# A change to a kernel

A Trainium2 kernel in raw Bass. Each change is traced through the code before it is run; then its result is given, and at the end why.

## The inputs

From the reference program:

~~~python
kernel_name = 'mk_cond_resid_d2_seqx_r8_648957'
_drawn_inputs = setup_inputs
def setup_inputs(seed: int=0):
    np.random.seed(seed)
    _w = jnp.asarray
    def _rec_inputs():
        import jax
        import jax.numpy as jnp
        _rk = jax.random.key(seed)
        x = -7.109e-05 + 0.9999 * jax.random.normal(jax.random.fold_in(_rk, 1), (64, 32, 512), jnp.float32)
        _lenS = 32 - jax.random.randint(jax.random.fold_in(_rk, 7), (64,), 0, max(1, 32 // 4) + 1, jnp.int32)
        _lenS2 = 32 - jax.random.randint(jax.random.fold_in(_rk, 8), (64,), 0, max(1, 32 // 4) + 1, jnp.int32)
        itok_B_0_15 = jax.random.randint(jax.random.fold_in(_rk, 11), (64,), 0, 16, jnp.int32)
        itok_B_0_23 = jax.random.randint(jax.random.fold_in(_rk, 12), (64,), 0, 24, jnp.int32)
        return (x, itok_B_0_15, itok_B_0_23)
    x, itok_B_0_15, itok_B_0_23 = _rec_inputs()
    def _L0_cond_setup():
        import jax, jax.numpy as jnp
        import numpy as np
        B, C, T = (64, 32, 512)
        S, D = (16, 32)
        key = jax.random.key(seed)
        k1, k2, k3 = jax.random.split(key, 3)
        x = jax.random.normal(k1, (B, C, T), dtype=jnp.float32)
        condition = jax.random.randint(k2, (B,), 0, S, dtype=jnp.int64)
        bound = float(np.sqrt(6.0 / C))
        weights = jax.random.uniform(k3, (S, C, D), dtype=jnp.float32, minval=-bound, maxval=bound)
        return {'x': x, 'condition': condition, 'weights': weights}
    _L0_cond_all = _L0_cond_setup()
    _L0_cond_in = {k: v for k, v in _L0_cond_all.items() if k in ('weights',)}
    del _L0_cond_all
    def _L1_cond_setup():
        import jax, jax.numpy as jnp
        import numpy as np
        R = 16
        ALPHA = 32
        SCALING = ALPHA / R
        SLOTS = 32
        IN_F = 512
        OUT_F = 512
        B, T = (8, 128)
        key = jax.random.key(seed)
        k1, k2, k3, k4, k5, k6 = jax.random.split(key, 6)
        x = jax.random.normal(k1, (B, T, IN_F), dtype=jnp.float32)
        adapter_mapping = jax.random.randint(k2, (B,), 0, SLOTS, dtype=jnp.int32)
        W = jax.random.normal(k3, (OUT_F, IN_F), dtype=jnp.float32) * 0.02
        b = jax.random.normal(k4, (OUT_F,), dtype=jnp.float32) * 0.02
        lora_As = jax.random.normal(k5, (SLOTS, IN_F, R), dtype=jnp.float32) * 0.02
        lora_Bs = jax.random.normal(k6, (SLOTS, R, OUT_F), dtype=jnp.float32) * 0.02
        return {'x': x, 'adapter_mapping': adapter_mapping, 'W': W, 'b': b, 'lora_As': lora_As, 'lora_Bs': lora_Bs}
    _L1_cond_all = _L1_cond_setup()
    _L1_cond_in = {k: v for k, v in _L1_cond_all.items() if k in ('W', 'b', 'lora_As', 'lora_Bs')}
    del _L1_cond_all
    return {'x': x, 'itok_B_0_15': itok_B_0_15, 'itok_B_0_23': itok_B_0_23, 'L0_cond_weights': _L0_cond_in['weights'], 'L1_cond_W': _L1_cond_in['W'], 'L1_cond_b': _L1_cond_in['b'], 'L1_cond_lora_As': _L1_cond_in['lora_As'], 'L1_cond_lora_Bs': _L1_cond_in['lora_Bs']}
def setup_inputs(seed=0):
    import zlib
    import numpy as np
    out = dict(_drawn_inputs(seed))
    spreads = {}
    factors = {'L1_cond_b': 5.712}
    for name, (base, spread) in spreads.items():
        noise = np.random.default_rng([zlib.crc32(name.encode()), seed]).standard_normal(out[name].shape)
        drawn = base * np.exp(spread * noise) if base else spread * noise
        out[name] = jnp.asarray(drawn.astype(out[name].dtype))
    for name, factor in factors.items():
        out[name] = (out[name] * factor).astype(out[name].dtype)
    return out
~~~

## The kernel

This version passes the check below.

~~~python
from contextlib import ExitStack
import concourse.bass as bass
from concourse import mybir
F32 = mybir.dt.float32
F32R = mybir.dt.float32r
BF16 = mybir.dt.bfloat16
I32 = mybir.dt.int32
U32 = mybir.dt.uint32
ALU = mybir.AluOpType
P = 128
ALPHA = 32
def lora_residual_program(nc, first, xt, ids_row, ids_of_p, w0, bias, lora_a, lora_b, out):
    _, SLOTS_1ST, O = first.shape
    KC = SLOTS_1ST - 2
    TILES = xt.shape[0] + 2
    C, S0, _ = w0.shape
    SLOTS, _, _, R = lora_a.shape
    T = KC * P
    J = P // C
    JR = J * R
    B = TILES * J
    SCALING = float(ALPHA // R)
    WARM_UP = 10
    NX = 3
    NA = 3
    NB = 3
    X0, W_AT, X1 = 0, 1, 1 + KC
    HALF = O // 2
    HJ = J // 2
    AC = HJ * R
    NW = AC + HALF
    WROW = AC + HALF + 2 * AC
    A_AT = (0, AC + HALF)
    MOV = (0, AC)
    H_PS = (0, HALF)
    Z_PS = (AC, 0)
    LAST = TILES - 1
    assert C == 32 and 2 * R == 32 and J == 4 and O == T == 512 and TILES % 2 == 0
    out_rows = out.rearrange("b c t -> (b c) t")
    with ExitStack() as ctx:
        def sb(name, shape, dt):
            return ctx.enter_context(nc.sbuf_tensor(name, shape, dt))
        def sem(name):
            return ctx.enter_context(nc.semaphore(name))
        ident = sb("ident", [P, P], F32)
        own_mask = sb("own_mask", [P, P], F32)
        own_mask0 = sb("own_mask0", [JR, J, C], F32)
        zeros = sb("zeros", [P, P], BF16)
        scratch = sb("scratch", [P, 1], F32)
        ids_sb = sb("ids_sb", [1, 2 * B], I32)
        ids_p_sb = sb("ids_p_sb", [P, TILES + 1], I32)
        r_of_p = sb("r_of_p", [P, 1], F32)
        b_index = sb("b_index", [P, TILES], U32)
        b_index_slot = [sb(f"b_index_slot{s}", [P, 1], U32) for s in range(NB)]
        w0_raw = sb("w0_raw", [C, S0, C], F32)
        m_raw = [sb(f"m_raw{s}", [P, P], F32) for s in range(2)]
        m_hi = [sb(f"m_hi{s}", [P, P], F32R) for s in range(2)]
        m_lo = [sb(f"m_lo{s}", [P, P], F32R) for s in range(2)]
        first_sb = sb("first_sb", [P, KC + 2, O], F32)
        wa = sb("wa", [P, KC, 2, 2, WROW], F32R)
        a_raw = [sb(f"a_raw{s}", [P, J, KC, R], F32) for s in range(NA)]
        a0_sb = sb("a0_sb", [P, KC, JR], F32)
        bias_sb = sb("bias_sb", [P, O], F32)
        b_raw = [sb(f"b_raw{s}", [P, O], F32) for s in range(NB)]
        b_hi = [sb(f"b_hi{s}", [P, O], F32R) for s in range(2)]
        b_lo = [sb(f"b_lo{s}", [P, O], F32R) for s in range(2)]
        x_raw = [sb(f"x_raw{n}", [P, KC, P], F32) for n in range(NX)]
        x_hi = [sb(f"x_hi{s}", [P, KC, P], F32R) for s in range(2)]
        x_lo = [sb(f"x_lo{s}", [P, KC, P], F32R) for s in range(2)]
        h_split = [sb(f"h_split{s}", [P, J, 2, R], F32R) for s in range(2)]
        ht_sb = [sb(f"ht_sb{s}", [P, P], F32R) for s in range(2)]
        ht0_sb = sb("ht0_sb", [JR, P], F32)
        z_hi = [sb(f"z_hi{s}", [P, O], F32R) for s in range(2)]
        z_lo = [sb(f"z_lo{s}", [P, O], F32R) for s in range(2)]
        y_sb = [sb(f"y_sb{s}", [P, O], F32) for s in range(2)]
        z_ps = [ctx.enter_context(nc.psum_tensor(f"z_ps{s}", [P, 2, 512], F32)) for s in range(2)]
        y_ps = [ctx.enter_context(nc.psum_tensor(f"y_ps{s}", [P, 512], F32)) for s in range(2)]
        y_last = ctx.enter_context(nc.psum_tensor("y_last", [P, 512], F32))
        ht_ps = ctx.enter_context(nc.psum_tensor("ht_ps", [P, 512], F32))
        ids_loaded = sem("ids_loaded")
        ids_p_loaded = sem("ids_p_loaded")
        w0_loaded = sem("w0_loaded")
        bias_loaded = sem("bias_loaded")
        first_loaded = [sem(f"first_loaded{n}") for n in range(3)]
        x_loaded = [sem(f"x_loaded{n}") for n in range(NX)]
        a_loaded = [sem(f"a_loaded{s}") for s in range(NA)]
        b_gathered = [sem(f"b_gathered{s}") for s in range(NB)]
        y_stored = [sem(f"y_stored{s}") for s in range(2)]
        zeros_ready = sem("zeros_ready")
        ident_zero = sem("ident_zero")
        ident_ready = sem("ident_ready")
        mask_zero = sem("mask_zero")
        mask0_step = sem("mask0_step")
        mask_ready = sem("mask_ready")
        m_zero = sem("m_zero")
        r_ready = sem("r_ready")
        b_index_ready = sem("b_index_ready")
        b_index_copied = sem("b_index_copied")
        w0_plus_i = sem("w0_plus_i")
        m_raw_ready = sem("m_raw_ready")
        m_hi_ready = sem("m_hi_ready")
        w_plus_i = sem("w_plus_i")
        w_hi_ready = sem("w_hi_ready")
        w_ready = sem("w_ready")
        x_hi_ready = sem("x_hi_ready")
        x_ready = sem("x_ready")
        a_hi_ready = sem("a_hi_ready")
        a_ready = sem("a_ready")
        a0_ready = sem("a0_ready")
        b_hi_ready = sem("b_hi_ready")
        b_ready = sem("b_ready")
        m_ready = sem("m_ready")
        main_done = sem("main_done")
        h_hi_ready = sem("h_hi_ready")
        h_ready = sem("h_ready")
        ht_computed = sem("ht_computed")
        ht_ready = sem("ht_ready")
        lora_done = sem("lora_done")
        z_hi_ready = sem("z_hi_ready")
        z_ready = sem("z_ready")
        y_computed = sem("y_computed")
        y_ready = sem("y_ready")
        block = ctx.enter_context(nc.Block())
        def cols(half):
            return slice(half * HALF, (half + 1) * HALF)
        def x_of(u):
            if u < 2:
                return first_sb[:, (X0, X1)[u], :].rearrange("p (k r) -> p k r", k=KC)
            return x_raw[(u - 2) % NX][:, :, :]
        def w_raw(k):
            return first_sb[:, W_AT + k, :]
        def a_half(u, half):
            return a_raw[u % NA][:, half * HJ:(half + 1) * HJ, :, :].rearrange("p j k r -> p k j r")
        def a_place(u, half, lo):
            row, at = (0, A_AT[1] + half * AC) if u == LAST else (half, A_AT[u % 2])
            return wa[:, :, lo, row, at:at + AC].rearrange("p k (j r) -> p k j r", j=HJ)
        def h_of(u):
            if u == LAST:
                return z_ps[1][:, 0, HALF:HALF + 2 * AC].rearrange("p (a j r) -> p a j r", a=2, j=HJ)
            at = H_PS[u % 2]
            return z_ps[u % 2][:, :, at:at + AC].rearrange("p a (j r) -> p a j r", j=HJ)
        def h_part(u, e):
            return h_split[u % 2][:, :, e, :].rearrange("p (a j) r -> p a j r", a=2)
        def z_of(u, half):
            return z_ps[u % 2][:, half, Z_PS[u % 2]:Z_PS[u % 2] + HALF]
        def w_place(k, lo):
            return wa[:, k, lo, :, AC:AC + HALF]
        def w_whole(k):
            return w_raw(k).rearrange("p (a o) -> p a o", a=2)
        @block.sync
        def _(sp):
            adapters = [sp.alloc_register(f"adapter{j}") for j in range(J)]
            def load_first(n):
                at = slice(2 * n, 2 * n + 2)
                sp.dma_start(first_sb[:, at, :], first[:, at, :]).then_inc(first_loaded[n], 16)
            def load_x(u):
                if u >= 2 + NX:
                    sp.wait_ge(x_ready, u - NX)
                sp.dma_start(x_raw[(u - 2) % NX][:, :, :], xt[u - 2]).then_inc(x_loaded[(u - 2) % NX], 16)
            def load_a(u):
                if u == NA:
                    sp.wait_ge(a0_ready, 1)
                elif u > NA:
                    sp.wait_ge(a_ready, 2 * (u - NA))
                sp.load(adapters, ids_sb[0:1, u * J:(u + 1) * J])
                for j in range(J):
                    slot = sp.snap(adapters[j], min_val=0, max_val=SLOTS - 1)
                    sp.dma_start(a_raw[u % NA][:, j:j + 1, :, :].rearrange("p j k r -> p j (k r)"),
                                 lora_a[bass.ds(slot, 1)].rearrange("s p k r -> p s (k r)")
                                 ).then_inc(a_loaded[u % NA], 16)
            def store_y(u):
                sp.wait_ge(y_ready, u + 1)
                sp.dma_start(out_rows[u * P:(u + 1) * P, :], y_sb[u % 2][:, :]).then_inc(y_stored[u % 2], 16)
            for n in range(3):
                load_first(n)
            sp.wait_ge(ids_loaded, 16)
            load_a(1)
            load_x(2)
            sp.dma_start(w0_raw[:, :, :], w0).then_inc(w0_loaded, 16)
            load_a(2)
            load_x(3)
            sp.dma_start(bias_sb[:, :], bias.rearrange("(a o) -> a o", a=1).broadcast_to([P, O])
                         ).then_inc(bias_loaded, 16)
            load_x(4)
            for u in range(1, TILES):
                if u + 2 < TILES:
                    load_a(u + 2)
                if u + 4 < TILES:
                    load_x(u + 4)
                if u >= 2:
                    store_y(u - 2)
            store_y(LAST - 1)
            for half in range(2):
                sp.wait_ge(y_ready, LAST + 1 + half)
                sp.dma_start(out_rows[LAST * P:(LAST + 1) * P, cols(half)],
                             y_sb[LAST % 2][:, cols(half)]).then_inc(y_stored[LAST % 2], 16)
            sp.wait_ge(y_stored[0], 16 * (TILES // 2))
            sp.wait_ge(y_stored[1], 16 * (TILES // 2 + 1))
        @block.gpsimd
        def _(pool):
            pool.memset(ident[:, :], 0.0).then_inc(ident_zero, 1)
            for s in range(2):
                pool.memset(m_raw[s][:, :], 0.0).then_inc(m_zero, 1)
            pool.wait_ge(ident_zero, 1)
            pool.affine_select(out=ident[:, :], in_=ident[:, :], compare_op=ALU.not_equal, fill=1.0,
                               base=0, pattern=[[-1, P]], channel_multiplier=1).then_inc(ident_ready, 1)
            pool.memset(own_mask0[:, :, :], SCALING).then_inc(mask0_step, 1)
            pool.wait_ge(mask0_step, 1)
            pool.affine_select(out=own_mask0[:, :, :], in_=own_mask0[:, :, :], compare_op=ALU.is_ge, fill=0.0,
                               base=0, pattern=[[-R, J], [0, C]], channel_multiplier=1).then_inc(mask0_step, 1)
            pool.wait_ge(mask0_step, 2)
            pool.affine_select(out=own_mask0[:, :, :], in_=own_mask0[:, :, :], compare_op=ALU.is_ge, fill=0.0,
                               base=R - 1, pattern=[[R, J], [0, C]], channel_multiplier=-1).then_inc(mask0_step, 1)
            pool.wait_ge(ids_p_loaded, 16)
            pool.tensor_copy(r_of_p[:, :], ids_p_sb[:, TILES:TILES + 1]).then_inc(r_ready, 1)
            pool.wait_ge(r_ready, 1)
            pool.tensor_scalar(b_index[:, :], ids_p_sb[:, 0:TILES], float(R), r_of_p[:, 0:1],
                               ALU.mult, ALU.add).then_inc(b_index_ready, 1)
            pool.wait_ge(b_index_ready, 1)
            def gather_b(u):
                s = u % NB
                if u >= NB:
                    pool.wait_ge(b_gathered[s], 16 * (u // NB))
                if u == NB:
                    pool.wait_ge(lora_done, 2)
                elif u > NB:
                    pool.wait_ge(b_ready, u - NB)
                pool.tensor_copy(b_index_slot[s][:, :], b_index[:, u:u + 1]).then_inc(b_index_copied, 1)
                pool.wait_ge(b_index_copied, u + 1)
                pool.indirect_dma_start(
                    b_raw[s][:, :], None, lora_b.rearrange("s r o -> (s r) o"),
                    bass.IndirectOffsetOnAxis(ap=b_index_slot[s][:, 0:1], axis=0)).then_inc(b_gathered[s], 16)
            def split_m(u):
                s = u % 2
                pool.wait_ge(m_raw_ready, u + 1)
                if u >= 2:
                    pool.wait_ge(y_computed, u - 1)
                pool.tensor_copy(m_hi[s][:, :], m_raw[s][:, :]).then_inc(m_hi_ready, 1)
                pool.wait_ge(m_hi_ready, u + 1)
                pool.tensor_tensor(m_lo[s][:, :], m_raw[s][:, :], m_hi[s][:, :], ALU.subtract).then_inc(m_ready, 1)
            for u in range(NB):
                gather_b(u)
            for u in range(TILES):
                split_m(u)
                if u + NB < TILES:
                    gather_b(u + NB)
        @block.scalar
        def _(act):
            act.dma_start(ids_sb[:, :], ids_row).then_inc(ids_loaded, 16)
            act.dma_start(ids_p_sb[:, :], ids_of_p).then_inc(ids_p_loaded, 16)
            act.wait_ge(zeros_ready, 1)
            act.copy(scratch[:, :], zeros[:, 0:1])
            adapters0 = [act.alloc_register(f"adapter0_{j}") for j in range(J)]
            act.wait_ge(ids_loaded, 16)
            act.load(adapters0, ids_sb[0:1, 0:J])
            for j in range(J):
                slot = act.snap(adapters0[j], min_val=0, max_val=SLOTS - 1)
                act.dma_start(a_raw[0][:, j:j + 1, :, :].rearrange("p j k r -> p j (k r)"),
                              lora_a[bass.ds(slot, 1)].rearrange("s p k r -> p s (k r)")
                              ).then_inc(a_loaded[0], 16)
            conds = [act.alloc_register(f"cond{j}") for j in range(J)]
            def build_m(u):
                s = u % 2
                if u >= 2:
                    act.wait_ge(m_ready, u - 1)
                act.load(conds, ids_sb[0:1, B + u * J:B + (u + 1) * J])
                slots = [act.snap(conds[j], min_val=0, max_val=S0 - 1) for j in range(J)]
                for j in range(J):
                    q = slice(j * C, (j + 1) * C)
                    last = act.copy(m_raw[s][q, q], w0_raw[:, bass.ds(slots[j], 1), :])
                last.then_inc(m_raw_ready, 1)
            def round_x(u):
                if u == 1:
                    act.wait_ge(first_loaded[2], 16)
                else:
                    act.wait_ge(x_loaded[(u - 2) % NX], 16 * ((u - 2) // NX + 1))
                if u >= 3:
                    act.wait_ge(main_done, u - 1)
                act.copy(x_hi[u % 2][:, :, :], x_of(u)).then_inc(x_hi_ready, 1)
            def round_w(k):
                act.wait_ge(w_plus_i, k + 1)
                act.copy(w_place(k, 0), w_whole(k)).then_inc(w_hi_ready, 1)
            def round_a(u):
                act.wait_ge(a_loaded[u % NA], 16 * J * (u // NA + 1))
                if u >= 3:
                    act.wait_ge(main_done, u - 1)
                for half in range(2):
                    act.copy(a_place(u, half, 0), a_half(u, half)).then_inc(a_hi_ready, 1)
            def round_b(u):
                act.wait_ge(b_gathered[u % NB], 16 * (u // NB + 1))
                if u >= 3:
                    act.wait_ge(lora_done, 2 * (u - 1))
                act.copy(b_hi[u % 2][:, :], b_raw[u % NB][:, :]).then_inc(b_hi_ready, 1)
            def round_h(u):
                act.wait_ge(main_done, u + 1)
                if u >= 3:
                    act.wait_ge(ht_computed, u - 2)
                act.copy(h_part(u, 0), h_of(u)).then_inc(h_hi_ready, 1)
            def round_z(u, half):
                act.wait_ge(lora_done, 2 * u + half + 1)
                if u >= 2:
                    act.wait_ge(y_computed, u - 1)
                act.copy(z_hi[u % 2][:, cols(half)], z_of(u, half)).then_inc(z_hi_ready, 1)
            round_w(0)
            round_w(1)
            act.wait_ge(a_loaded[0], 16 * J)
            act.copy(a0_sb[:, :, :].rearrange("p k (j r) -> p k j r", j=J),
                     a_raw[0][:, :, :, :].rearrange("p j k r -> p k j r")).then_inc(a0_ready, 1)
            round_w(2)
            round_x(1)
            round_a(1)
            round_w(KC - 1)
            act.wait_ge(m_zero, 2)
            for u in range(1, TILES):
                if u >= 2:
                    round_h(u - 1)
                if u < LAST:
                    round_x(u + 1)
                    round_a(u + 1)
                round_b(u)
                if u == 1:
                    act.wait_ge(w0_plus_i, 1)
                build_m(u - 1)
                if u == LAST:
                    build_m(u)
                    round_h(u)
                for half in range(2):
                    round_z(u - 1, half)
            for half in range(2):
                round_z(LAST, half)
        @block.vector
        def _(dve):
            nc.vector.memset(zeros[:, :], 0.0).then_inc(zeros_ready, 1)
            nc.vector.memset(own_mask[:, :], 0.0).then_inc(mask_zero, 1)
            dve.wait_ge(mask_zero, 1)
            for j in range(J):
                q = slice(j * C, (j + 1) * C)
                last = nc.vector.memset(own_mask[q, q], SCALING)
            last.then_inc(mask_ready, 1)
            def rest_x(u):
                dve.wait_ge(x_hi_ready, u)
                nc.vector.tensor_tensor(x_lo[u % 2][:, :, :], x_of(u), x_hi[u % 2][:, :, :],
                                        ALU.subtract).then_inc(x_ready, 1)
            def add_identity(k):
                dve.wait_ge(first_loaded[(W_AT + k) // 2], 16)
                diagonal = w_raw(k)[:, k * P:(k + 1) * P]
                nc.vector.tensor_tensor(diagonal, diagonal, ident[:, :], ALU.add).then_inc(w_plus_i, 1)
            def rest_w(k):
                dve.wait_ge(w_hi_ready, k + 1)
                nc.vector.tensor_tensor(w_place(k, 1), w_whole(k), w_place(k, 0),
                                        ALU.subtract).then_inc(w_ready, 1)
            def rest_a(u):
                for half in range(2):
                    dve.wait_ge(a_hi_ready, 2 * (u - 1) + half + 1)
                    nc.vector.tensor_tensor(a_place(u, half, 1), a_half(u, half), a_place(u, half, 0),
                                            ALU.subtract).then_inc(a_ready, 1)
            def rest_b(u):
                dve.wait_ge(b_hi_ready, u)
                nc.vector.tensor_tensor(b_lo[u % 2][:, :], b_raw[u % NB][:, :], b_hi[u % 2][:, :],
                                        ALU.subtract).then_inc(b_ready, 1)
            def rest_h(u):
                dve.wait_ge(h_hi_ready, u)
                nc.vector.tensor_tensor(h_part(u, 1), h_of(u), h_part(u, 0), ALU.subtract).then_inc(h_ready, 1)
            def mask_ht(u):
                if u == 0:
                    dve.wait_ge(main_done, 1)
                    nc.vector.tensor_tensor(ht0_sb[:, :], ht_ps[0:JR, 0:P],
                                            own_mask0[:, :, :].rearrange("p j c -> p (j c)"),
                                            ALU.mult).then_inc(ht_ready, 1)
                    return
                dve.wait_ge(ht_computed, u)
                nc.vector.tensor_tensor(ht_sb[u % 2][:, :], ht_ps[:, 0:P], own_mask[:, :],
                                        ALU.mult).then_inc(ht_ready, 1)
            def rest_z(u, half):
                dve.wait_ge(z_hi_ready, 2 * u + half + 1)
                nc.vector.tensor_tensor(z_lo[u % 2][:, cols(half)], z_of(u, half), z_hi[u % 2][:, cols(half)],
                                        ALU.subtract).then_inc(z_ready, 1)
            def finish_y(u):
                dve.wait_ge(y_computed, u + 1)
                if u >= 2:
                    dve.wait_ge(y_stored[u % 2], 16 * (u // 2))
                nc.vector.tensor_tensor(y_sb[u % 2][:, :], y_ps[u % 2][:, :], bias_sb[:, :],
                                        ALU.add).then_inc(y_ready, 1)
            dve.wait_ge(ident_ready, 1)
            add_identity(0)
            rest_w(0)
            add_identity(1)
            add_identity(2)
            rest_w(1)
            add_identity(3)
            rest_w(2)
            rest_x(1)
            rest_a(1)
            rest_w(3)
            dve.wait_ge(mask_ready, 1)
            dve.wait_ge(mask0_step, 3)
            for u in range(1, LAST):
                if u >= 2:
                    rest_h(u - 1)
                rest_x(u + 1)
                rest_a(u + 1)
                if u == 1:
                    dve.wait_ge(w0_loaded, 16)
                    nc.vector.tensor_tensor(w0_raw[:, :, :], w0_raw[:, :, :],
                                            ident[0:C, 0:C].rearrange("p (a d) -> p a d", a=1).broadcast_to([C, S0, C]),
                                            ALU.add).then_inc(w0_plus_i, 1)
                mask_ht(u - 1)
                if u == 2:
                    dve.wait_ge(bias_loaded, 16)
                if u >= 2:
                    finish_y(u - 2)
                rest_b(u)
                for half in range(2):
                    rest_z(u - 1, half)
            rest_h(LAST - 1)
            rest_b(LAST)
            mask_ht(LAST - 1)
            finish_y(LAST - 2)
            rest_h(LAST)
            rest_z(LAST - 1, 0)
            rest_z(LAST - 1, 1)
            mask_ht(LAST)
            rest_z(LAST, 0)
            finish_y(LAST - 1)
            rest_z(LAST, 1)
            dve.wait_ge(y_stored[LAST % 2], 16 * (LAST // 2))
            for half in range(2):
                dve.wait_ge(y_computed, LAST + 1 + half)
                nc.vector.tensor_tensor(y_sb[LAST % 2][:, cols(half)], (y_ps[LAST % 2], y_last)[half][:, cols(half)],
                                        bias_sb[:, cols(half)], ALU.add).then_inc(y_ready, 1)
        @block.tensor
        def _(pe):
            pe.wait_ge(zeros_ready, 1)
            for _ in range(WARM_UP):
                nc.tensor.matmul(ht_ps[:, :].rearrange("p (a c) -> p a c", c=P), zeros[:, :],
                                 zeros[:, :].rearrange("p (a c) -> p a c", a=1).broadcast_to([P, 512 // P, P]),
                                 start=True, stop=True)
            def products(u, k, target, moving, first, last):
                s = u % 2
                for lo_x, lo_w in ((0, 0), (0, 1), (1, 0)):
                    done = nc.tensor.matmul(target, (x_lo if lo_x else x_hi)[s][:, k, :], moving(lo_w),
                                            start=first and not lo_x and not lo_w, stop=last and lo_x == 1,
                                            skip_group_check=True)
                return done
            def main_chunk(u, k, half):
                s = u % 2
                if u == 1 and half == 0:
                    pe.wait_ge(w_ready, k + 1)
                return products(u, k, z_ps[s][:, half, 0:NW],
                                lambda lo: wa[:, k, lo, half, MOV[s]:MOV[s] + NW], k == 0, k == KC - 1)
            def wait_main(u):
                pe.wait_ge(x_ready, u)
                pe.wait_ge(a_ready, 2 * u)
                if u >= 2:
                    pe.wait_ge(z_ready, 2 * (u - 1))
            def transpose_h(u):
                pe.wait_ge(h_ready, u)
                nc.tensor.transpose(ht_ps[:, 0:P],
                                    h_split[u % 2][:, :, :, :].rearrange("p j e r -> p (j e r)").bitcast(F32),
                                    ident[:, :]).then_inc(ht_computed, 1)
            def lora(u, half):
                pe.wait_ge(ht_ready, u + 1)
                if u == 0:
                    pe.wait_ge(b_gathered[0], 16)
                    nc.tensor.matmul(z_of(0, half), ht0_sb[:, :], b_raw[0][0:JR, cols(half)], start=False,
                                     stop=True, skip_group_check=True).then_inc(lora_done, 1)
                    return
                pe.wait_ge(b_ready, u)
                for b_part in (b_hi, b_lo):
                    last = nc.tensor.matmul(z_of(u, half), ht_sb[u % 2][:, :], b_part[u % 2][:, cols(half)],
                                            start=False, stop=True, skip_group_check=True)
                last.then_inc(lora_done, 1)
            def mix(u, half=None):
                s = u % 2
                at = slice(0, O) if half is None else cols(half)
                target = (y_last if half == 1 else y_ps[s])[:, at]
                pe.wait_ge(z_ready, 2 * u + (2 if half is None else half + 1))
                pe.wait_ge(m_ready, u + 1)
                if u >= 2:
                    pe.wait_ge(y_ready, u - 1)
                nc.tensor.matmul(target, m_hi[s][:, :], z_hi[s][:, at], start=True, stop=False,
                                 skip_group_check=True)
                nc.tensor.matmul(target, m_lo[s][:, :], z_hi[s][:, at], start=False, stop=False,
                                 skip_group_check=True)
                nc.tensor.matmul(target, m_hi[s][:, :], z_lo[s][:, at], start=False, stop=True,
                                 skip_group_check=True).then_inc(y_computed, 1)
            def first_chunk(k):
                pe.wait_ge(w_plus_i, k + 1)
                for half in range(2):
                    last = nc.tensor.matmul(z_of(0, half), x_of(0)[:, k, :], w_raw(k)[:, cols(half)],
                                            start=k == 0, stop=k == KC - 1, skip_group_check=True)
                return last
            pe.wait_ge(first_loaded[0], 16)
            first_chunk(0)
            first_chunk(1)
            first_chunk(2)
            pe.wait_ge(a0_ready, 1)
            for k in range(KC):
                nc.tensor.matmul(ht_ps[0:JR, 0:P], a0_sb[:, k, :], x_of(0)[:, k, :], start=k == 0,
                                 stop=k == KC - 1, skip_group_check=True)
            first_chunk(3).then_inc(main_done, 1)
            for u in range(1, LAST):
                wait_main(u)
                main_chunk(u, 0, 0)
                main_chunk(u, 0, 1)
                if u >= 2:
                    mix(u - 2)
                    transpose_h(u - 1)
                main_chunk(u, 1, 0)
                main_chunk(u, 1, 1)
                lora(u - 1, 0)
                lora(u - 1, 1)
                main_chunk(u, 2, 0)
                main_chunk(u, 2, 1)
                main_chunk(u, 3, 0)
                main_chunk(u, 3, 1).then_inc(main_done, 1)
            def last_chunk(k, half):
                n = (HALF + 2 * AC, HALF)[half]
                return products(LAST, k, z_ps[1][:, half, 0:n], lambda lo: wa[:, k, lo, half, AC:AC + n],
                                k == 0, k == KC - 1)
            wait_main(LAST)
            last_chunk(0, 0)
            last_chunk(1, 0)
            mix(LAST - 2)
            transpose_h(LAST - 1)
            last_chunk(2, 0)
            last_chunk(3, 0).then_inc(main_done, 1)
            lora(LAST - 1, 0)
            lora(LAST - 1, 1)
            last_chunk(0, 1)
            last_chunk(1, 1)
            transpose_h(LAST)
            last_chunk(2, 1)
            lora(LAST, 0)
            mix(LAST - 1)
            last_chunk(3, 1)
            lora(LAST, 1)
            mix(LAST, 0)
            mix(LAST, 1)
def kernel(**inputs):
    import numpy as _np
    import concourse.bacc as _bacc
    from concourse import mybir as _mybir
    from concourse.bass_utils import run_bass_kernel_spmd as _run
    x = _np.asarray(inputs["x"])
    B, C, T = x.shape
    J, KC = P // C, T // P
    TILES = B // J
    cond = _np.asarray(inputs["itok_B_0_15"])
    adapter = _np.asarray(inputs["itok_B_0_23"])
    w0 = _np.asarray(inputs["L0_cond_weights"])
    lora_a = _np.asarray(inputs["L1_cond_lora_As"])
    R = lora_a.shape[2]
    xt = x.reshape(TILES, P, KC, P).transpose(0, 3, 2, 1)
    wt = _np.asarray(inputs["L1_cond_W"]).T.reshape(KC, P, -1).transpose(1, 0, 2)
    ids_of_p = _np.repeat(adapter.reshape(TILES, J).T, C, axis=0)
    ids_of_p[:, 0] = adapter[_np.arange(P) // R % J]
    laid = {
        "first": _np.concatenate([xt[0].reshape(P, 1, T), wt, xt[1].reshape(P, 1, T)], axis=1),
        "xt": xt[2:],
        "ids_row": _np.concatenate([adapter, cond]).astype(_np.int32).reshape(1, 2 * B),
        "ids_of_p": _np.concatenate([ids_of_p, (_np.arange(P) % R).reshape(P, 1)], axis=1).astype(_np.int32),
        "w0": w0.transpose(1, 0, 2),
        "bias": _np.asarray(inputs["L1_cond_b"]),
        "lora_a": lora_a.reshape(-1, KC, P, R).transpose(0, 2, 1, 3),
        "lora_b": _np.asarray(inputs["L1_cond_lora_Bs"]),
    }
    nc = _bacc.Bacc("TRN2", target_bir_lowering=False, num_devices=1)
    arrays, args = {}, []
    for name in laid:
        a = _np.ascontiguousarray(laid[name])
        arrays[f"in_{name}"] = a
        args.append(nc.dram_tensor(f"in_{name}", a.shape, _mybir.dt.from_np(a.dtype), kind="ExternalInput").ap())
    args.append(nc.dram_tensor("out", x.shape, _mybir.dt.float32, kind="ExternalOutput").ap())
    lora_residual_program(nc, *args)
    r = _run(nc, [arrays], core_ids=[0])
    return r.results[0]["out"]
~~~

## The check

Each version is built for the chip and then run in the instruction-level simulator with its race detector on. The run must end, and the outputs must be finite and agree with the reference within bounds. A version can fail by a data race, a semaphore race, a deadlock, NaN or inf, wrong values, a read of memory that it has not written, or a refusal by the build. The simulator fills memory that was never written with NaN and refuses most reads of bytes that still belong to an earlier tile.

## Change 1, to the kernel above

~~~diff
--- before.py
+++ after.py
@@ -72,6 +72,7 @@
         ht0_sb = sb("ht0_sb", [JR, P], F32)
         z_hi = [sb(f"z_hi{s}", [P, O], F32R) for s in range(2)]
         z_lo = [sb(f"z_lo{s}", [P, O], F32R) for s in range(2)]
+        z_sb = sb("z_sb", [P, O], F32)
         y_sb = [sb(f"y_sb{s}", [P, O], F32) for s in range(2)]
         z_ps = [ctx.enter_context(nc.psum_tensor(f"z_ps{s}", [P, 2, 512], F32)) for s in range(2)]
         y_ps = [ctx.enter_context(nc.psum_tensor(f"y_ps{s}", [P, 512], F32)) for s in range(2)]
@@ -118,6 +119,8 @@
         lora_done = sem("lora_done")
         z_hi_ready = sem("z_hi_ready")
         z_ready = sem("z_ready")
+        z_copied = sem("z_copied")
+        z_end_copied = sem("z_end_copied")
         y_computed = sem("y_computed")
         y_ready = sem("y_ready")
         block = ctx.enter_context(nc.Block())
@@ -240,7 +243,7 @@
                 pool.tensor_tensor(m_lo[s][:, :], m_raw[s][:, :], m_hi[s][:, :], ALU.subtract).then_inc(m_ready, 1)
             for u in range(NB):
                 gather_b(u)
-            for u in range(TILES):
+            for u in range(LAST):
                 split_m(u)
                 if u + NB < TILES:
                     gather_b(u + NB)
@@ -326,8 +329,10 @@
                     round_h(u)
                 for half in range(2):
                     round_z(u - 1, half)
-            for half in range(2):
-                round_z(LAST, half)
+            act.wait_ge(lora_done, 2 * LAST + 1)
+            act.copy(z_sb[:, cols(0)], z_of(LAST, 0)).then_inc(z_copied, 1)
+            act.wait_ge(lora_done, 2 * LAST + 2)
+            act.copy(z_sb[:, HALF:HALF + HALF // 2], z_of(LAST, 1)[:, 0:HALF // 2]).then_inc(z_copied, 1)
         @block.vector
         def _(dve):
             nc.vector.memset(zeros[:, :], 0.0).then_inc(zeros_ready, 1)
@@ -420,9 +425,9 @@
             rest_z(LAST - 1, 0)
             rest_z(LAST - 1, 1)
             mask_ht(LAST)
-            rest_z(LAST, 0)
             finish_y(LAST - 1)
-            rest_z(LAST, 1)
+            dve.wait_ge(lora_done, 2 * LAST + 2)
+            nc.vector.tensor_copy(z_sb[:, HALF + HALF // 2:O], z_of(LAST, 1)[:, HALF // 2:HALF]).then_inc(z_end_copied, 1)
             dve.wait_ge(y_stored[LAST % 2], 16 * (LAST // 2))
             for half in range(2):
                 dve.wait_ge(y_computed, LAST + 1 + half)
@@ -470,19 +475,28 @@
                     last = nc.tensor.matmul(z_of(u, half), ht_sb[u % 2][:, :], b_part[u % 2][:, cols(half)],
                                             start=False, stop=True, skip_group_check=True)
                 last.then_inc(lora_done, 1)
-            def mix(u, half=None):
+            def mix(u):
                 s = u % 2
-                at = slice(0, O) if half is None else cols(half)
-                target = (y_last if half == 1 else y_ps[s])[:, at]
-                pe.wait_ge(z_ready, 2 * u + (2 if half is None else half + 1))
+                pe.wait_ge(z_ready, 2 * u + 2)
                 pe.wait_ge(m_ready, u + 1)
                 if u >= 2:
                     pe.wait_ge(y_ready, u - 1)
-                nc.tensor.matmul(target, m_hi[s][:, :], z_hi[s][:, at], start=True, stop=False,
+                nc.tensor.matmul(y_ps[s][:, :], m_hi[s][:, :], z_hi[s][:, :], start=True, stop=False,
                                  skip_group_check=True)
-                nc.tensor.matmul(target, m_lo[s][:, :], z_hi[s][:, at], start=False, stop=False,
+                nc.tensor.matmul(y_ps[s][:, :], m_lo[s][:, :], z_hi[s][:, :], start=False, stop=False,
                                  skip_group_check=True)
-                nc.tensor.matmul(target, m_hi[s][:, :], z_lo[s][:, at], start=False, stop=True,
+                nc.tensor.matmul(y_ps[s][:, :], m_hi[s][:, :], z_lo[s][:, :], start=False, stop=True,
+                                 skip_group_check=True).then_inc(y_computed, 1)
+            def mix_last(half):
+                pe.wait_ge(m_raw_ready, LAST + 1)
+                if half == 0:
+                    pe.wait_ge(z_copied, 1)
+                    pe.wait_ge(y_ready, LAST - 1)
+                else:
+                    pe.wait_ge(z_copied, 2)
+                    pe.wait_ge(z_end_copied, 1)
+                nc.tensor.matmul((y_ps[LAST % 2], y_last)[half][:, cols(half)], m_raw[LAST % 2][:, :],
+                                 z_sb[:, cols(half)], start=True, stop=True,
                                  skip_group_check=True).then_inc(y_computed, 1)
             def first_chunk(k):
                 pe.wait_ge(w_plus_i, k + 1)
@@ -531,12 +545,12 @@
             last_chunk(1, 1)
             transpose_h(LAST)
             last_chunk(2, 1)
+            mix(LAST - 1)
             lora(LAST, 0)
-            mix(LAST - 1)
             last_chunk(3, 1)
             lora(LAST, 1)
-            mix(LAST, 0)
-            mix(LAST, 1)
+            mix_last(0)
+            mix_last(1)
 def kernel(**inputs):
     import numpy as _np
     import concourse.bacc as _bacc
~~~

### Trace

1. The diff, in order.
 - New SBUF tensor `z_sb` [128, 512] F32.
 - New semaphores `z_copied`, `z_end_copied`.
 - Pool: `split_m` runs for u = 0..14 only.
 - ACT: `round_z(15, half)` is replaced by a copy of `z_of(15,0)` and a copy of the first 128 columns of `z_of(15,1)`, both into `z_sb`.
 - DVE: both `rest_z(15, …)` go. A wait `lora_done` >= 32 and a `tensor_copy` of the last 128 columns of `z_of(15,1)` are added.
 - PE: `mix` loses its half form. `mix_last(half)` multiplies `m_raw[1]` by `z_sb` in plain F32 into `y_ps[1]` or `y_last`.
 - PE tail: `mix(14)` moves before `lora(15,0)`.

2. Constants. J = 4, B = 64, TILES = 16, LAST = 15, O = 512, HALF = 256, R = 16, AC = 32, WROW = 352. PSUM: `z_ps` 2 × 2 banks, `y_ps` 2, `y_last` 1, `ht_ps` 1, which is 8 of 8, with nothing added. SBUF grows by 2 KiB per partition. The largest tensors are `wa` (16 × 352 × 4 = 22528 B) and `first_sb` (12288 B). The total is near 90 KiB, far below the 208 KiB usable.

3. Does the shorter Pool loop lose a gather? `gather_b(u + NB)` runs when u + 3 < 16, so the last trip that needs it is u = 12. Trips 13 and 14 only split. All sixteen gathers remain.

4. Who still waits on `m_ready`? It now ends at 15. `build_m(15)` waits for `m_ready` >= 14, given by `split_m(13)`, the last reader of `m_raw[1]`. `mix(14)` waits for 15, given by `split_m(14)`. No remaining wait asks for 16.

5. Is `m_raw[1]` complete for the PE? Its off-diagonal zeros come from the Pool memset. ACT passes `act.wait_ge(m_zero, 2)` before any `build_m`, and `m_raw_ready` reaches 16 on the last copy of `build_m(15)`, ACT being strict FIFO. `mix_last` waits for `m_raw_ready` >= 16. The four 32 × 32 diagonal blocks plus zeros cover 128 × 128, and nothing writes `m_raw[1]` afterwards.

6. Are the operands legal and the values right? Stationary `m_raw[1]` [128,128] F32 and moving `z_sb[:, cols(half)]` [128,256] F32 have the same dtypes as `first_chunk`, and the output of 256 fp32 fits one bank. The same matrix is stationary as with `m_hi` + `m_lo`, so the product is the same with no hi/lo split. `start=True` opens a fresh group in each target bank.

7. Is every byte of `z_sb` written before it is read? `cols(0)` = 0:256 comes from ACT, `z_copied` = 1. `HALF:HALF + HALF // 2` = 256:384 comes from ACT, `z_copied` = 2. 384:512 comes from DVE, `z_end_copied` = 1. `mix_last(0)` waits for the first; `mix_last(1)` waits for `z_copied` >= 2 and `z_end_copied` >= 1. Each semaphore has one incrementing engine, so no wait can be met by a foreign increment.

8. Can the moved `mix(14)` close a cycle? It needs `z_ready` >= 30, `m_ready` >= 15, `y_ready` >= 13. DVE reaches `rest_z(14,1)`, which brings 30, after `rest_h(15)`. That needs `round_h(15)`, which waits for `main_done` >= 16 from `last_chunk(3,0)`, earlier on PE. ACT's `round_z(14, …)` needs `lora_done` 29 and 30, also earlier. Its `y_computed` >= 13 comes from `mix(12)`. `finish_y(12)`, run in trip u = 14, gives `y_ready` 13. Next, `lora(15,0)` needs `ht_ready` 16 from `mask_ht(15)`, which needs only `transpose_h(15)`, issued before `mix(14)`. DVE's `finish_y(14)` waits for `y_computed` 15, and its new `lora_done` 32 wait follows with nothing on PE depending on later DVE work. No cycle.

9. Counts at the end. `y_computed`: 15 from `mix(0..14)`, then 16 and 17. The final DVE waits are LAST + 1 = 16 and 17. `y_ready` ends at 17, as the stores expect. Reuse of `y_ps[1]`: `mix_last(0)` waits for `y_ready` >= 14, given by `finish_y(13)`. `y_last` has no earlier user.

10. The removed `round_z(15)` carried `y_computed` >= 14, which guarded `z_hi[1]`. That tensor is no longer written for tile 15, and `z_sb` has no earlier reader.

11. PSUM banks at the tail. `z_of(15,0)` is bank 0 of `z_ps[1]`. ACT reads it from `lora_done` 31 while PE runs `last_chunk(3,1)` and `lora(15,1)` in bank 1: separate banks.

12. Which engines then touch bank 1 of `z_ps[1]`? ACT: `act.wait_ge(lora_done, 2 * LAST + 2)`, then a read of columns 0:128. DVE: `dve.wait_ge(lora_done, 2 * LAST + 2)`, then a read of columns 128:256. Both are released by the same increment, 32. Does either wait for the other? ACT increments `z_copied`, which only PE awaits. DVE increments `z_end_copied`, also only for PE. Nothing orders the two reads.

13. Do disjoint columns separate them? Both halves span all 128 partitions of one 2 KiB bank. The Trainium skill's PSUM page states that two different engines on one bank × quadrant at once raise `PSUM_COLLISION`, ScalarE-read with VectorE-read included and disjoint columns included, with wrong data for the readers. Address-level disjointness therefore does not close this.

14. Would they overlap in time? Between `lora_done` 31 and 32 PE runs five 256-column matmuls, roughly 0.5 µs, against an ACT copy of 0.2–0.3 µs fixed plus 0.2 µs. DVE's `finish_y(14)` starts even earlier, after `mix(14)`. Both engines are probably idle on the same wait and start together.

15. Did the earlier code have such a pair? There DVE's `rest_z(u, half)` waits for ACT's `z_hi_ready` of the same half, so ACT has moved to the other bank. `y_last` likewise keeps the PE write of half 1 out of the bank DVE reads for half 0. The new pair is the first unordered two-engine access within one bank. Whether the detector counts read against read cannot be settled from the printed lines.

16. Weighing. Values, counts, deadlock, space and initialisation all close. The one remaining fault is the unordered ACT and DVE reads of bank 1 of `z_ps[1]`, both released at `lora_done` = 32. The forecast is a PSUM bank conflict, with real room for a pass if only pairs with a write are reported.

Verdict before the run: it fails with a data race (chance of passing: 40 in 100).

### Result

The version failed with a data race.

~~~text
PsumBankConflict: PSUM bank conflict (core 0): Activation READ(z_ps1) and the earlier DVE READ(z_ps1) both use PSUM bank 3, partitions 0-31, and nothing orders them: the earlier instruction is DVE instruction #152 and engine Activation is only synchronized with DVE instructions through #150.
Prior Instruction I-2013 : DVE TensorCopy wait:S[lora_done]>=32 out=[dt.float32@z_sb_set+384:[[512, 128], [1, 128]]] in=[dt.float32@z_ps1_set+640:[[1024, 128], [1, 128]]]  update:S[z_end_copied]++1
Current Instruction I-1695 : ACT TensorCopy wait:S[lora_done]>=32 out=[dt.float32@z_sb_set+256:[[512, 128], [1, 128]]] in=[dt.float32@z_ps1_set+512:[[1024, 128], [1, 128]]]  update:S[z_copied]++1
~~~

## Trying a fix

Step 12 found it: bank 3 is bank 1 of `z_ps[1]`; I-1695 (ACT, offset 512) and I-2013 (DVE #152, offset 640) both wait for `lora_done` >= 32, with ACT synchronized only through #150. One read must wait for the other; `z_copied` >= 2 already marks ACT's end.

~~~diff
--- before.py
+++ after.py
@@ -427,5 +427,5 @@
             mask_ht(LAST)
             finish_y(LAST - 1)
-            dve.wait_ge(lora_done, 2 * LAST + 2)
+            dve.wait_ge(z_copied, 2)
             nc.vector.tensor_copy(z_sb[:, HALF + HALF // 2:O], z_of(LAST, 1)[:, HALF // 2:HALF]).then_inc(z_end_copied, 1)
             dve.wait_ge(y_stored[LAST % 2], 16 * (LAST // 2))
~~~

The second `z_copied` increment follows ACT's read of bank 1, which itself waits for `lora_done` 32, so DVE's read comes after both PE's writes and ACT's read. ACT's tail waits only on PE, and PE needs no DVE work beyond `finish_y(13)` before `lora_done` 32, so no cycle forms. Counts and space stay. The remaining risk is a later fault that the first report hid, such as one in `mix_last`; none shows in the code. Chance of passing: 93 in 100.

The patched version passed the check.

The pass confirms that ordering DVE's read behind ACT's removes the conflict; the patched version was not run on a chip. It cures the fault, keeps the split copy and gives up only the overlap of the two reads. "PE needs no DVE work beyond `finish_y(13)`" is false: `mix(14)` needs `rest_z(14, 1)` and `lora(15, 0)` needs `mask_ht(15)`; both precede the patched wait. No other such pair shows.

## Why change 1 failed

The Trainium skill's PSUM page gives the rule: two engines need ordering per bank × 32-partition quadrant, reads against reads and disjoint columns included. Before the change, `rest_z` waited for the `z_hi_ready` of its own half, so ACT had finished reading it. That page measures `PSUM_COLLISION` and wrong data when such reads overlap; overlap is likely here, since one increment released both, but this was not run on a chip.

The trace in hindsight. Steps 12 and 13 decided it. Step 8 is false in two phrases. The first is that `mask_ht(15)` "needs only `transpose_h(15)`". It also stands behind `rest_z(14, 0)` and `rest_z(14, 1)` on the DVE queue, so it follows `z_hi_ready` 30 as well. The second is "nothing on PE depending on later DVE work": `mix_last(1)` waits for `z_end_copied`, which the DVE copy after that wait raises, as steps 7 and 12 say. There is still no cycle, because `lora(15,1)`, which brings `lora_done` to 32, comes before `mix_last(1)` on PE. In the patched version the DVE copy waits for ACT's copy instead, which itself waits only for that PE work, so the order stays free of a cycle. The doubt in step 15, whether read against read is reported, is settled: it is. Step 14's timing was an estimate, and the result does not measure it.

To carry over. When two of PE, ACT and DVE access PSUM, check that semaphores order them wherever they touch the same bank × quadrant, even at disjoint columns and even when both only read.
